# A change to a kernel

A Trainium2 kernel in raw Bass. Each change is traced through the code before it is run; then its result is given, and at the end why.

## The inputs

From the reference program:

~~~python
kernel_name = 'mk_adaln_attn_ffn_d1_seqx_r4_7b1700'
~~~

The reference program's inputs, by name, type and shape:

~~~text
x: float32 [64, 64, 256]
itok_B_0_2: int32 [64]
L0_cond_Wi0: float32 [5, 256, 1024]
L0_cond_Wi1: float32 [5, 256, 1024]
L0_cond_Wo: float32 [5, 1024, 256]
L0_cond_sWi0: float32 [256, 1024]
L0_cond_sWi1: float32 [256, 1024]
L0_cond_sWo: float32 [1024, 256]
L0_cond_g0: float32 [512, 256]
L0_cond_g1: float32 [256, 2]
L0_attn_Wq: float32 [256, 256]
L0_attn_bq: float32 [256]
L0_attn_Wk: float32 [256, 256]
L0_attn_bk: float32 [256]
L0_attn_Wv: float32 [256, 256]
L0_attn_bv: float32 [256]
L0_attn_Wo: float32 [256, 256]
L0_attn_bo: float32 [256]
L0_cond2_expert_wi: float32 [4, 256, 1024]
L0_cond2_expert_wo: float32 [4, 1024, 256]
L0_cond2_share_wi: float32 [3, 256, 1024]
L0_cond2_share_wo: float32 [3, 1024, 256]
L0_cond2_gate_vecs: float32 [3, 4]
L0_cond2_gate_w1: float32 [1024, 256]
L0_cond2_gate_w2: float32 [256, 4]
L0_ffn_rW1: float32 [256, 1024]
L0_ffn_rb1: float32 [1024]
L0_ffn_rW2: float32 [1024, 1024]
L0_ffn_rb2: float32 [1024]
L0_ffn_rW3: float32 [1024, 8]
L0_ffn_rb3: float32 [8]
L0_ffn_eW1: float32 [8, 256, 1024]
L0_ffn_eb1: float32 [8, 1024]
L0_ffn_eW2: float32 [8, 1024, 256]
L0_ffn_eb2: float32 [8, 256]
~~~

## The kernel

This version passes the check below. Parts that the changes do not touch are left out, as marked.

~~~python
import numpy as np
import concourse.bass as bass
from concourse import mybir
from contextlib import ExitStack
F32, F16, BF16, I32, U32 = (mybir.dt.float32, mybir.dt.float16, mybir.dt.bfloat16,
                            mybir.dt.int32, mybir.dt.uint32)
ALU = mybir.AluOpType
ACT = mybir.ActivationFunctionType
AX = mybir.AxisListType
ds = bass.ds
B, S, D, F = 64, 64, 256, 1024
NT = B * S
KC, FC = D // 128, F // 128
H, HD = 16, 16
TYPES, E2 = 3, 4
NE, CAP = 8, int(S / 8 * 1.25)
GB = 4
CH = GB * S
NCH = (B + TYPES * (GB - 1)) // GB
NTP = NT + CH
# ... lines 21 to 24 left out
NA = B // GB
# ... lines 26 to 28 left out
SX, SW = 4.0, 64.0
SH = SX * SW
SO = SH * SW
SY, SA = 16.0, 16.0
SQ = SY * SA
SZ = 8.0
SR = SZ * SW
SEO, SCW = 64.0, 16.0
MASKED = -1e30
C_SHARE = (0, 1, 2)
C_EXP = 3
E_SHARE = ((12, 13), (1, 2), (11, 14))
E_EXP = 3
ATTN_W = 0
# ... lines 43 to 48 left out
def build(nc, a):
    ctx = ExitStack()
    with ctx:
# ... lines 52 to 58 left out
        xh = sb("xh", [128, 2, KC, NTP], F16)
        wstage = sb("wstage", [128, 2, MAT], F32)
        misc = sb("misc", [128, 6656], F32)
        row = sb("row", [128, 128], F32)
        pidx = sb("pidx", [128, 1], F32)
        ident = sb("ident", [128, 128], F32)
# ... lines 65 to 69 left out
        head_mask = sb("head_mask", [128, 8], F32)
# ... lines 71 to 73 left out
        small = sb("small", [128, 232], F32)
        gate_in = sb("gate_in", [128, 4, KC, B + GB], F32)
        gates = sb("gates", [128, B, 4], F32)
        bias = sb("bias", [128, 8 + 16 + 64], F32)
# ... lines 78 to 81 left out
        ps = ctx.enter_context(nc.psum_tensor("ps", [128, 8, 512], F32))
        def region(slot, nbytes, dt, at=0):
# ... lines 84 to 87 left out
        at = [0]
        def attn_buf(nbytes, dt):
            v = region(ATTN_WORK, nbytes, dt, at[0])
            at[0] += nbytes
            assert at[0] <= 8 * SLOT * 2
            return v
        ex = attn_buf(2048, F32).rearrange("p (k n) -> p k n", k=KC)
        sh = attn_buf(2048, F32).rearrange("p (k n) -> p k n", k=KC)
        xin = attn_buf(2048, F32).rearrange("p (k n) -> p k n", k=KC)
        x1 = attn_buf(2048, F32).rearrange("p (k n) -> p k n", k=KC)
# ... lines 98 to 104 stand in the diff
        oh_ = attn_buf(2048, F16).rearrange("p (h k n) -> p h k n", h=2, k=KC)
        def vp(r, j):
            return ps[:, 6 + r, :].rearrange("p (g c) -> p g c", c=2 * HD)[:, :, j * HD:(j + 1) * HD]
        def vb(part, r, j):
# ... lines 109 to 111 left out
        sm = small[:, 32:64].rearrange("p (r n) -> p r n", r=2)
        rs = small[:, 64:96].rearrange("p (r n) -> p r n", r=2)
        h1 = region(H1_SLOT, 16384, F16).rearrange("p (f h n) -> p f h n", f=FC, h=2)
        h2 = region(H2_SLOT, 16384, F16).rearrange("p (f h n) -> p f h n", f=FC, h=2)
        zsrc = region(ZSRC_SLOT, 8192, F32).rearrange("p (j k n) -> p j k n", j=4, k=KC)
# ... lines 117 to 138 left out
        ebf = misc[:, 1024:2048].bitcast(F16).rearrange("p (u b h n) -> p u b h n", u=2, b=2, h=2)
        x1f = misc[:, 2560:3072].rearrange("p (u k n) -> p u k n", u=2, k=KC)
        yo = misc[:, 3072:3584].rearrange("p (u b k n) -> p u b k n", u=2, b=2, k=KC)
        ab = bias[:, 0:8].rearrange("p (w k) -> p w k", w=4)
# ... lines 143 to 148 stand in the diff
        starts, nchunks = small[:, 216:219], small[:, 220:223]
        gsum, tmp3 = small[:, 224:227], small[:, 228:231]
# ... lines 151 to 159 left out
        T_START, T_OFFC, T_OFFE, T_POS, T_PERM = 0, 20, 40, 64, 84
        cshare_d = scratch("cshare_d", [128, KC, NTP], F32)
        cexp_d = scratch("cexp_d", [128, KC, NTP], F32)
        x1_d = scratch("x1_d", [128, KC, NT], F32)
        src_d = [scratch(f"src{j}_d", [128, KC, NTP], F32) for j in range(4)]
        eout_d = scratch("eout_d", [NE * PER_E, 2 * D], F16)
        s = {n: sem(n) for n in (
            "iotas", "dve", "small_in", "bias_in", "type_oh", "order_mm", "batch_oh", "perm_mm", "pexp",
# ... lines 168 to 174 stand in the diff
            "w3_in", "w3",
            "oh", "pos_mm", "ssub", "sexp", "slot_oh", "zt_mm", "zt", "dp_mm", "xe_hi", "xe_lo", "ct_mm", "ct",
            "eb1", "eb2_in", "eb2", "m_mm", "m_t", "m_hi", "m_lo", "m_out", "ev", "eo_hi", "eo_lo", "eo_st0", "eo_st1", "eo_st2", "eo_st3",
            "fin_in0", "fin_in1", "fin_mm", "fin", "fin_st0", "fin_st1")}
        class FfnPass:
            def __init__(self, name, iters, n, gated, dynamic, two_experts, slots, need_w, out_d, feat):
# ... lines 181 to 184 left out
                self.l1, self.hi, self.h, self.l2, self.ev, self.feat_done, self.st = (
                    sem(f"{name}_{x}") for x in ("l1", "hi", "hidden", "l2", "evac", "feat", "store"))
# ... lines 187 to 201 left out
        ce = FfnPass("ce", NCH // 2, CH, True, True, False, C_EXP, 12, cexp_d, 0)
        es = [FfnPass(f"s{j}", B // 16, 512, False, False, False, E_SHARE[j], 14 + (0, 3, 5)[j], src_d[1 + j], 1 + j)
# ... lines 204 to 206 left out
        def before(p):
            return {"ce": cs, "s1": es[0], "s2": es[1], "ee": es[2]}.get(p.name)
        def w16(slot, part, col, width=128):
# ... lines 210 to 215 stand in the diff
            nc.gpsimd.iota(row[:, :], [[1, 128]], base=0, channel_multiplier=0,
                           allow_small_or_imprecise_dtypes=True).then_inc(s["iotas"], 1)
            nc.gpsimd.iota(pidx[:, :], [[1, 1]], base=0, channel_multiplier=1,
                           allow_small_or_imprecise_dtypes=True).then_inc(s["iotas"], 1)
            loads = [(a["c_swi0"], 0, SW, None), (a["c_swi1"], 1, SW, None), (a["c_swo"], 2, SW, None)]
# ... lines 221 to 232 left out
            loads += [(a["m_w1"][0], MOE_W[0][0], SW, (es[2].l2, 2 * es[2].iters)), (a["m_w2"][0], MOE_W[0][1], SW, None)]
            for e in range(1, NE):
                wait = (s["slot_oh"], 1) if e == 1 else (s["m_out"], 2 * (e - 1))
# ... lines 236 to 243 stand in the diff
                        pool.wait_ge(s["w_ready"], i)
                    fetch(i + 1)
                if wait is not None:
                    pool.wait_ge(*wait)
                st = wstage[:, i % 2, :]
                hi, lo = (arena[:, slot * SLOT + h * MAT:slot * SLOT + (h + 1) * MAT] for h in (0, 1))
                nc.gpsimd.tensor_scalar(st, st, scale, None, ALU.mult).then_inc(s["wchain"], 1)
                pool.wait_ge(s["wchain"], 2 * i + 1)
# ... lines 252 to 257 stand in the diff
            sp.dma_start(gate_vec, a["gv"].partition_broadcast(128)).then_inc(s["small_in"], 16)
            sp.dma_start(bias[:, :], a["bias"]).then_inc(s["bias_in"], 16)
# ... lines 260 to 264 left out
            def x_group(g, u, fresh=False):
# ... lines 266 to 268 left out
                for j in range(8):
                    load_x(xf[:, u, :, j * S:(j + 1) * S], g * 16 + (8 * u + j)).then_inc(s[f"x_in{u}"], 16)
            def stores(p):
                def store(i, half, n):
# ... lines 273 to 278 left out
                    sp.dma_start(p.out_d[:, :, ds(first, p.n)], outb[:, :, 0:p.n]).then_inc(p.st, 16)
# ... lines 280 to 306 left out
            def exsh(c):
                sp.dma_start(ex, cexp_d[:, :, ds(c * CH, CH)]).then_inc(s["exsh_in"], 16)
                sp.dma_start(sh, cshare_d[:, :, ds(c * CH, CH)]).then_inc(s["exsh_in"], 16)
# ... lines 310 to 325 stand in the diff
            sp.dma_start(misc[:, 4608:6656], a["e_g1"]).then_inc(s["gw_in"], 16)
            sp.dma_start(misc[:, 1024:1032], a["e_g2"]).then_inc(s["gw_in"], 16)
            sp.dma_start(misc[:, 2560:2624], a["r_w3"]).then_inc(s["w3_in"], 16)
            def z_load(k):
                for j in range(4):
                    sp.dma_start(zsrc[:, j, :, :], src_d[j][:, :, ds(k * CH, CH)]).then_inc(s["z_in"], 16)
# ... lines 332 to 344 left out
            with sp.Fori(0, NP // 2) as half_t:
                t = half_t * 2
                for u in range(2):
                    sp.wait_ge(s["fin"], t + (u + 1))
                    sp.wait_ge(s["tables"], 1)
                    for b2 in range(2):
                        b = sp.value_load(tbl[0:1, ds(t * 2 + (2 * u + b2 + T_PERM), 1)], min_val=0, max_val=B - 1)
                        sp.dma_start(a["out"][ds(b, 1)].rearrange("b p (k n) -> p (b k) n", k=KC),
                                     yo[:, u, b2, :, :]).then_inc(s[f"fin_st{u}"], 16)
# ... lines 354 to 356 left out
        def _(pe):
            mm = nc.tensor.matmul
            pe.wait_ge(s["type_oh"], 1)
            mm(ps[:, 0, 0:TYPES], ones[0:B, :], type_oh, start=True, stop=True)
            mm(ps[0:B, 1, 0:TYPES], upper[0:B, 0:B], type_oh, start=True, stop=True).then_inc(s["order_mm"], 1)
            pe.wait_ge(s["batch_oh"], 1)
            mm(ps[0:1, 2, 0:B], pidx[0:B, 0:1], batch_oh, start=True, stop=True).then_inc(s["perm_mm"], 1)
            def ffn(p):
                pe.wait_ge(s["w_ready"], p.need_w)
                if p is cs:
                    pe.wait_ge(s["tables"], 1)
# ... lines 368 to 374 stand in the diff
                def at_chunk(i, half):
                    if not p.dynamic:
                        return 0, (i * 2 + half) * 512
# ... lines 378 to 382 left out
                def weight(off, half, matrix, part, col):
# ... lines 384 to 386 left out
                    return arena[:, ds(off + base, 128)]
                def first(i, st, place):
                    half, f = divmod(st, FC)
# ... lines 390 to 395 stand in the diff
                            for n, (wp, xp) in enumerate(SPLIT):
                                last = mm(ps[:, bank, col:col + p.n], weight(off, half, g, wp, k * F + f * 128),
                                          xh[:, xp, k, ds(start, p.n)],
                                          start=(k == 0 and n == 0), stop=(k == KC - 1 and n == 2))
                    last.then_inc(p.l1, 1)
                def second(i, st, place):
# ... lines 402 to 407 stand in the diff
                            last = mm(ps[:, 4 + 2 * half + m, 0:p.n],
                                      weight(place[0], half, 2 if p.gated else 1, wp, f * D + m * 128),
                                      hid[:, st % 4, hp, 0:p.n], start=(f == 0 and n == 0),
                                      stop=(f == FC - 1 and n == 2))
                    if f == FC - 1:
                        last.then_inc(p.l2, 1)
# ... lines 414 to 450 left out
            def wide_products(dst, w, m, data):
                for k in range(KC):
                    for j, (wp, xp) in enumerate(SPLIT):
                        last = mm(dst, w16(ATTN_W, wp, (w * KC + k) * D + m * 128), data(xp, k),
                                  start=(k == 0 and j == 0), stop=(k == KC - 1 and j == 2))
# ... lines 456 to 494 stand in the diff
                                last = mm(ps[:, 6 + b // 2, (b % 2) * D:(b % 2 + 1) * D],
                                          yd[:, yp, k, b, :, :].rearrange("p r n -> p (r n)"),
                                          w16(ATTN_W, wp, (2 * KC + k) * D, D),
# ... lines 498 to 521 stand in the diff
            with pe.Fori(2, NA) as c:
                attn(c, True, True)
            attn(NA, False, True)
# ... lines 525 to 608 left out
            def expert_in(e, par, st):
                half, f = divmod(st, FC)
# ... lines 611 to 619 left out
            def expert_out(e, par, st):
                half, f = divmod(st, FC)
# ... lines 622 to 668 left out
        def _(act):
            fn = nc.scalar.activation
# ... lines 671 to 678 left out
            def ffn(p):
                def hidden(i, st):
                    act.wait_ge(p.l1, i * 16 + (st + 1))
                    bank, col = p.bank(st, 0)
# ... lines 683 to 688 left out
                def evacuate(i, half):
# ... lines 690 to 692 left out
                    if p.two_experts:
                        if half == 0:
# ... lines 695 to 697 left out
                            fn(outb[:, :, 0:p.n], ps[:, 4:6, 0:p.n], ACT.Copy,
                               scale=wab[:, 0, ds(i, 1)]).then_inc(p.ev, 1)
                        return
                    if not (isinstance(i, int) and i == 0 and half == 0):
                        act.wait_ge(p.st, i * 32 + 16 * half)
                    fn(outb[:, :, 0:p.n], ps[:, 4 + 2 * half:6 + 2 * half, 0:p.n], ACT.Copy,
                       scale=1 / SO).then_inc(p.ev, 1)
# ... lines 705 to 718 left out
            def gate(turn):
                act.wait_ge(s["gsub"], turn)
                fn(gates[:, :, 0:2 * turn], gates[:, :, 0:2 * turn], ACT.Exp).then_inc(s["gexp"], 1)
            ffn(cs)
            ffn(ce)
            gate(1)
            def y_parts(c):
# ... lines 726 to 754 stand in the diff
                    last.then_inc(s["o_hi"], 1)
                if new:
                    act.wait_ge(s["v_mm"], c + 1)
                    for r in range(2):
                        for j in range(2):
# ... lines 760 to 777 stand in the diff
            gate(2)
            def z_parts(k):
                act.wait_ge(s["z_sum"], k + 1)
                act.wait_ge(ee.l2, 2 * ee.iters)
                fn(xh[:, 0, :, ds(k * CH, CH)], zsrc[:, 0, :, :], ACT.Copy, scale=SZ).then_inc(s["z_hi"], 1)
            def rhidden(c, st, fresh):
                act.wait_ge(s["r_mm"], c * 16 + (st + 1))
                if st < FC:
                    src, dst, b_, scale = ps[:, st % 4, :], h1[:, st, 0, :], rb1[:, st:st + 1], 1.0
                else:
                    fo = st - FC
                    src, dst, b_, scale = ps[:, 4 + fo % 2, :], h2[:, fo, 0, :], rb2[:, fo:fo + 1], 1 / SW
# ... lines 790 to 792 left out
                fn(dst, src, ACT.Relu, bias=b_, scale=scale).then_inc(s["r_hi"], 1)
# ... lines 794 to 819 left out
            def ehidden(e, st):
                half, f = divmod(st, FC)
# ... lines 822 to 867 left out
        def _(dve):
            v = nc.vector
            links = [0]
            def link(ins):
                ins.then_inc(s["dve"], 1)
                links[0] += 1
                dve.wait_ge(s["dve"], links[0])
# ... lines 875 to 898 left out
            p0, p1, start, typ, t_ = (scr[:, 96 + 20 * j:116 + 20 * j] for j in range(5))
# ... lines 900 to 917 left out
            def x_group(g, u):
                dve.wait_ge(s["x_hi"], g + 1)
                v.scalar_tensor_tensor(xh[:, 1, :, ds(g * 512, 512)], xf[:, u, :, :], SX, xh[:, 0, :, ds(g * 512, 512)],
                                       ALU.mult, ALU.subtract).then_inc(s["x_lo"], 1)
# ... lines 922 to 942 left out
            link(v.scalar_tensor_tensor(gsum[:, 0:1], half_mask[:, 1:2], -64.0, pidx[:, 0:1], ALU.mult, ALU.add))
            link(v.tensor_scalar(scr[:, 0:64], row[:, 0:64], gsum[:, 0:1], MASKED, ALU.is_gt, ALU.mult))
            v.tensor_copy(causal[:, :, :], scr[:, 0:64].unsqueeze(1).to_broadcast([128, 8, S]))
# ... lines 946 to 952 stand in the diff
            def ffn(p):
                def hidden(i, st):
                    bank, col = p.bank(st, 1 if p.gated else 0)
                    src, n = ps[:, bank, col:col + p.n], i * 16 + (st + 1)
                    if p.gated:
# ... lines 958 to 960 left out
                        v.tensor_tensor(hid[:, st % 4, 1, 0:p.n], p.fbuf(st), hid[:, st % 4, 0, 0:p.n],
                                        ALU.subtract).then_inc(p.h, 1)
                    else:
                        dve.wait_ge(p.hi, n)
                        v.scalar_tensor_tensor(hid[:, st % 4, 1, 0:p.n], src, 0.0, hid[:, st % 4, 0, 0:p.n],
                                               ALU.max, ALU.subtract).then_inc(p.h, 1)
                def evacuate(i, half):
                    if p.two_experts:
                        if half == 0:
                            return
                        dve.wait_ge(p.l2, i * 2 + 2)
                        dve.wait_ge(p.ev, i * 2 + 1)
                        v.scalar_tensor_tensor(outb[:, :, 0:p.n], ps[:, 6:8, 0:p.n], wab[:, 1, ds(i, 1)],
                                               outb[:, :, 0:p.n], ALU.mult, ALU.add).then_inc(p.ev, 1)
                        dve.wait_ge(p.ev, i * 2 + 2)
                    else:
                        dve.wait_ge(p.ev, i * 2 + (half + 1))
                    nb = p.n // S
                    if p.dynamic:
                        c = i if p.two_experts else i * 2 + half
                        b0 = dve.value_load(tbl[0:1, ds(c + T_POS, 1)], min_val=0, max_val=B)
                    else:
                        b0 = (i * 2 + half) * nb
# ... lines 984 to 998 left out
            def gate(n_out, turn):
# ... lines 1000 to 1011 left out
                v.tensor_tensor(g, logits, over_j, ALU.subtract).then_inc(s["gsub"], 1)
# ... lines 1013 to 1015 left out
                link(v.tensor_tensor(g, g, over_j, ALU.mult))
                dve.sem_inc(s["gates"], 1)
# ... lines 1018 to 1042 stand in the diff
                v.reduce_max(mx[:, r, :], sc, AX.X).then_inc(s["mx"], 1)
# ... lines 1044 to 1087 stand in the diff
                        last = v.scalar_tensor_tensor(oh_[:, 1, m, :], ps[:, 4, m * CH:(m + 1) * CH], ab[:, 2, m:m + 1],
                                                      oh_[:, 0, m, :], ALU.add, ALU.subtract)
                    last.then_inc(s["o_lo"], 1)
                if new:
                    dve.wait_ge(s["v_hi"], c + 1)
                    for r in range(2):
                        for j in range(2):
# ... lines 1095 to 1120 stand in the diff
            gate(4, 2)
            dve.wait_ge(s["w3_in"], 16)
            raw = misc[:, 2560:2624].rearrange("p (f e) -> p f e", f=FC)
            link(v.tensor_scalar(w3[:, 0, :, :], raw, SW, None, ALU.mult))
            v.scalar_tensor_tensor(w3[:, 1, :, :], raw, SW, w3[:, 0, :, :], ALU.mult, ALU.subtract).then_inc(s["w3"], 1)
# ... lines 1126 to 1132 stand in the diff
                                zsrc[:, 0:2, :, :].rearrange("p j k n -> p j (k n)"),
                                zsrc[:, 2:4, :, :].rearrange("p j k n -> p j (k n)"), ALU.add).then_inc(s["zchain"], 1)
                dve.wait_ge(s["zchain"], k * 2 + 2)
                v.tensor_tensor(zsrc[:, 0, :, :], zsrc[:, 0, :, :], zsrc[:, 1, :, :], ALU.add).then_inc(s["z_sum"], 1)
                dve.wait_ge(s["z_hi"], k + 1)
                cols = ds(k * CH, CH)
                v.scalar_tensor_tensor(xh[:, 1, :, cols], zsrc[:, 0, :, :], SZ, xh[:, 0, :, cols],
                                       ALU.mult, ALU.subtract).then_inc(s["z_lo"], 1)
            def logits(c):
                dve.wait_ge(s["l_mm"], c + 1)
                v.scalar_tensor_tensor(logit[:, ds(c * 4, 4), :], ps[:, 6, 0:4 * NE].rearrange("p (t e) -> p t e", t=4),
                                       1 / (SR * SW), rb3.unsqueeze(1).to_broadcast([128, 4, NE]),
                                       ALU.mult, ALU.add).then_inc(s["logit"], 1)
            def router(c, previous, more):
                for st in range(16):
                    dve.wait_ge(s["r_hi"], c * 16 + (st + 1))
                    dst = h1[:, st, :, :] if st < FC else h2[:, st - FC, :, :]
                    v.tensor_tensor(dst[:, 1, :], gt[:, (st % 2) * 512:(st % 2 + 1) * 512], dst[:, 0, :],
                                    ALU.subtract).then_inc(s["r_lo"], 1)
# ... lines 1152 to 1254 left out
def kernel(**inputs):
# ... lines 1256 to 1258 left out
    def rows(w):
        *lead, r, n = w.shape
        return np.ascontiguousarray(np.moveaxis(w.reshape(*lead, r // 128, 128, n), -2, -3)).reshape(*lead, 128, -1)
    def cols(b):
# ... lines 1263 to 1291 left out
~~~

## The check

Each version is built for the chip and then run in the instruction-level simulator with its race detector on. The run must end, and the outputs must be finite and agree with the reference within bounds. A version can fail by a data race, a semaphore race, a deadlock, NaN or inf, wrong values, a read of memory that it has not written, or a refusal by the build. The simulator fills memory that was never written with NaN and refuses most reads of bytes that still belong to an earlier tile.

## Change 1, to the kernel above

~~~diff
--- before.py
+++ after.py
@@ -98,7 +98,7 @@
         yd = attn_buf(4096, F16).rearrange("p (h k b r n) -> p h k b r n", h=2, k=KC, b=GB, r=2)
         qh = attn_buf(2048, F16).rearrange("p (h k n) -> p h k n", h=2, k=KC)
         kh = attn_buf(2048, F16).rearrange("p (h k n) -> p h k n", h=2, k=KC)
-        kbd = attn_buf(16384, F16).rearrange("p (h m b n) -> p h m b n", h=2, m=KC, b=GB)
+        kbd = attn_buf(4096, F16).rearrange("p (h m b j n) -> p h m b j n", h=2, m=KC, b=GB, j=2)
         vbd = attn_buf(4096, F16).rearrange("p (h b c) -> p h b c", h=2, b=GB)
         prob = attn_buf(8192, F32).rearrange("p (r n) -> p r n", r=2)
         pt = attn_buf(8192, F16).rearrange("p (r h n) -> p r h n", r=2, h=2)
@@ -143,6 +143,7 @@
         rb1, rb2 = bias[:, 8:16], bias[:, 16:24]
         eb1 = bias[:, 24:88]
         rb3 = small[:, 96:104]
+        pair_mask = small[:, 112:114]
         eb1_now = small[:, 104:112]
         itok_i, itok_f, rank = small[0:B, 192:193].bitcast(I32), small[0:B, 193:194], small[0:B, 194:195]
         gate_vec, type_oh, cnt = small[:, 196:208], small[0:B, 208:211], small[:, 212:215]
@@ -168,7 +169,7 @@
             "tables", "consts",
             "w_in", "wchain", "w_ready", "x_in0", "x_in1", "x_hi", "x_lo",
             "gw_in", "grep", "ghid_mm", "ghid", "glog_mm", "gsub", "gexp", "gates",
-            "exsh_in", "y_mul", "y_sum", "y_hi", "y_lo", "y_dup", "qk_mm", "qk_hi", "qk_lo", "kbd", "s_mm",
+            "exsh_in", "y_mul", "y_sum", "y_hi", "y_lo", "qk_mm", "qk_hi", "qk_lo", "kbd", "s_mm",
             "mx", "sub", "exp", "norm", "p_ready", "t_mm", "pt_hi", "pt_lo", "pv_mm", "o_hi", "o_lo",
             "v_mm", "v_hi", "v_lo", "wo_mm", "xin_in", "xb", "x1", "x1_hi", "x1_lo", "x1_out",
             "z_in", "zchain", "z_sum", "z_hi", "z_lo", "r_mm", "r_t", "r_hi", "r_lo", "l_mm", "logit",
@@ -210,6 +211,13 @@
             lo = slot * SLOT + part * MAT + col
             return arena[:, lo:lo + width]
         SPLIT = ((0, 0), (0, 1), (1, 0))
+        y_twice = ex.rearrange("p k (b n) -> p (k b) n", b=GB).unsqueeze(2).to_broadcast([128, KC * GB, 2, S])
+        def heads(x):
+            return x.rearrange("p (h n) -> p h n", h=H)
+        def weighted(engine, buf, b0, nb, j):
+            b4 = buf.rearrange("p k (b n) -> p k b n", b=nb)
+            g = gates[:, ds(b0, nb), j:j + 1].rearrange("p b j -> p (b j)").unsqueeze(1).unsqueeze(3)
+            return engine.tensor_tensor(b4, b4, g.to_broadcast([128, KC, nb, S]), ALU.mult)
         block = ctx.enter_context(nc.Block())
         @block.gpsimd
         def _(pool):
@@ -236,8 +244,8 @@
                 loads += [(a["m_w1"][e], MOE_W[e % 2][0], SW, wait), (a["m_w2"][e], MOE_W[e % 2][1], SW, None)]
             def fetch(i):
                 pool.dma_start(wstage[:, i % 2, :], loads[i][0]).then_inc(s["w_in"], 16)
-            fetch(0)
-            for i, (_, slot, scale, wait) in enumerate(loads):
+            def cut_up(i):
+                _, slot, scale, wait = loads[i]
                 pool.wait_ge(s["w_in"], 16 * (i + 1))
                 if i + 1 < len(loads):
                     if i >= 1:
@@ -252,6 +260,32 @@
                 nc.gpsimd.tensor_copy(hi, st).then_inc(s["wchain"], 1)
                 pool.wait_ge(s["wchain"], 2 * i + 2)
                 nc.gpsimd.tensor_tensor(lo, st, hi, ALU.subtract).then_inc(s["w_ready"], 1)
+            fetch(0)
+            for i in range(17):
+                cut_up(i)
+            def y_make(c):
+                pool.wait_ge(s["exsh_in"], c * 32 + 32)
+                weighted(nc.gpsimd, ex, c * GB, GB, 0)
+                weighted(nc.gpsimd, sh, c * GB, GB, 1).then_inc(s["y_mul"], 1)
+                pool.wait_ge(s["y_mul"], c + 1)
+                nc.gpsimd.tensor_tensor(ex, ex, sh, ALU.add).then_inc(s["y_sum"], 1)
+            def normalise(c, r):
+                pool.wait_ge(s["norm"], c * 4 + (2 * r - 2))
+                p_ = heads(prob[:, r, :])
+                nc.gpsimd.tensor_tensor(p_, p_, rs[:, r, :].unsqueeze(2).to_broadcast([128, H, S]),
+                                        ALU.mult).then_inc(s["p_ready"], 1)
+            pool.wait_ge(s["gates"], 1)
+            y_make(0)
+            y_make(1)
+            with pool.Fori(1, NA - 1) as c:
+                y_make(c + 1)
+                normalise(c, 0)
+                normalise(c, 1)
+            for c in (NA - 1, NA):
+                normalise(c, 0)
+                normalise(c, 1)
+            for i in range(17, len(loads)):
+                cut_up(i)
         @block.sync
         def _(sp):
             sp.dma_start(itok_i, a["itok"]).then_inc(s["small_in"], 16)
@@ -310,16 +344,23 @@
             def xin_load(c):
                 for j in range(GB):
                     load_x(xin[:, :, j * S:(j + 1) * S], c * GB + j).then_inc(s["xin_in"], 16)
+            def x1_store(c):
+                sp.wait_ge(s["x1_lo"], c + 1)
+                sp.dma_start(x1_d[:, :, ds(c * CH, CH)], x1).then_inc(s["x1_out"], 16)
             exsh(0)
             xin_load(0)
-            with sp.Fori(0, NA - 1) as c:
-                sp.wait_ge(s["y_lo"], c + 1)
-                exsh(c + 1)
-                sp.wait_ge(s["x1_lo"], c + 1)
-                sp.dma_start(x1_d[:, :, ds(c * CH, CH)], x1).then_inc(s["x1_out"], 16)
-                xin_load(c + 1)
-            sp.wait_ge(s["x1_lo"], NA)
-            sp.dma_start(x1_d[:, :, NT - CH:NT], x1).then_inc(s["x1_out"], 16)
+            for c in range(1, 4):
+                sp.wait_ge(s["y_lo"], c)
+                exsh(c)
+            with sp.Fori(2, NA - 2) as c:
+                x1_store(c - 2)
+                xin_load(c - 1)
+                sp.wait_ge(s["y_lo"], c + 2)
+                exsh(c + 2)
+            for c in range(NA - 2, NA + 2):
+                x1_store(c - 2)
+                if c - 1 < NA:
+                    xin_load(c - 1)
             for p in es + [ee]:
                 stores(p)
             sp.wait_ge(s["gates"], 1)
@@ -368,7 +409,7 @@
                 if p is ce:
                     pe.wait_ge(s["consts"], 1)
                 if p is es[0]:
-                    pe.wait_ge(s["x1_lo"], NA)
+                    pe.wait_ge(s["pt_lo"], 4 * NA)
                 prev = before(p)
                 if prev is not None:
                     pe.wait_ge(prev.ev, prev.nev)
@@ -390,6 +431,8 @@
                     off, start = place
                     if p is cs and f == 0:
                         pe.wait_ge(s["x_lo"], i * 2 + (half + 1))
+                    if p is es[0] and f == 0:
+                        pe.wait_ge(s["x1_lo"], i * 4 + (2 * half + 2))
                     for g in range(2 if p.gated else 1):
                         bank, col = p.bank(st, g)
                         for k in range(KC):
@@ -402,6 +445,8 @@
                     half, f = divmod(st, FC)
                     if f == 0 and not (isinstance(i, int) and i == 0):
                         pe.wait_ge(p.ev, i * 2 + (half - 1))
+                    if p is es[0] and isinstance(i, int) and i == 0 and st == 0:
+                        pe.wait_ge(s["x1"], NA)
                     pe.wait_ge(p.h, i * 16 + (st + 1))
                     for m in range(2):
                         for n, (wp, hp) in enumerate(SPLIT):
@@ -456,39 +501,16 @@
                 return last
             def attn(c, new, old):
                 if new:
-                    pe.wait_ge(s["y_dup"], c + 1)
-                    if not isinstance(c, int) or c >= 2:
-                        pe.wait_ge(s["x1"], c - 1)
+                    pe.wait_ge(s["y_lo"], c + 1)
                     for w in range(2):
+                        if w == 1 and (not isinstance(c, int) or c >= 2):
+                            pe.wait_ge(s["x1"], c - 1)
                         for m in range(2):
                             last = wide_products(ps[:, 4 + w, m * CH:(m + 1) * CH], w, m,
                                                  lambda xp, k: yd[:, xp, k, :, 0, :])
-                    last.then_inc(s["qk_mm"], 1)
-                if old:
-                    pe.wait_ge(s["v_lo"], c)
-                    for r in range(2):
-                        pe.wait_ge(s["p_ready"], c * 2 + (r - 1))
-                        for hb in range(2):
-                            if r == 1:
-                                pe.wait_ge(s["pt_lo"], c * 4 + (hb - 3))
-                            for q in range(4):
-                                hp = hb * 4 + q
-                                last = nc.tensor.transpose(ps[:, 6 + hb, q * 128:(q + 1) * 128],
-                                                           prob[:, r, hp * 128:(hp + 1) * 128], ident[:, :])
-                            last.then_inc(s["t_mm"], 1)
-                    if new:
-                        pe.wait_ge(s["qk_lo"], c + 1)
-                    pe.wait_ge(s["pt_lo"], c * 4)
-                    for b in range(GB):
-                        r, b2 = divmod(b, 2)
-                        for hp in range(8):
-                            o, n0 = 32 * (hp % 4), (hp // 4) * CH + b * S
-                            for j, (vp, pp) in enumerate(SPLIT):
-                                col = hp * 128 + b2 * S
-                                last = mm(ps[o:o + 32, 4, n0:n0 + S], vbd[:, vp, b, hp * 32:(hp + 1) * 32],
-                                          pt[:, r, pp, col:col + S], start=(j == 0), stop=(j == 2))
-                    last.then_inc(s["pv_mm"], 1)
-                if new:
+                        last.then_inc(s["qk_mm"], 1)
+                    if old:
+                        pe.wait_ge(s["v_lo"], c)
                     for b in range(GB):
                         for k in range(KC):
                             for j, (yp, wp) in enumerate(SPLIT):
@@ -498,24 +520,54 @@
                                           start=(k == 0 and j == 0), stop=(k == KC - 1 and j == 2))
                     last.then_inc(s["v_mm"], 1)
                 if old:
-                    pe.wait_ge(s["o_lo"], c)
-                    if not new:
-                        pe.wait_ge(s["x1"], c - 1)
-                    for m in range(2):
-                        last = wide_products(ps[:, 5, m * CH:(m + 1) * CH], 3, m, lambda xp, k: oh_[:, xp, k, :])
-                    last.then_inc(s["wo_mm"], 1)
+                    for r in range(2):
+                        pe.wait_ge(s["p_ready"], c * 2 + (r - 1))
+                        for hb in range(2):
+                            for q in range(4):
+                                hp = hb * 4 + q
+                                last = nc.tensor.transpose(ps[:, 2 * r + hb, q * 128:(q + 1) * 128],
+                                                           prob[:, r, hp * 128:(hp + 1) * 128], ident[:, :])
+                            last.then_inc(s["t_mm"], 1)
+                    if new:
+                        pe.wait_ge(s["qk_lo"], c * 2 + 1)
+                    else:
+                        pe.wait_ge(s["v_lo"], c)
+                    for b in range(GB):
+                        r, b2 = divmod(b, 2)
+                        if b2 == 0:
+                            pe.wait_ge(s["pt_lo"], c * 4 + (2 * r - 2))
+                        for hp in range(8):
+                            o, n0 = 32 * (hp % 4), (hp // 4) * CH + b * S
+                            for j, (vp, pp) in enumerate(SPLIT):
+                                col = hp * 128 + b2 * S
+                                last = mm(ps[o:o + 32, 4, n0:n0 + S], vbd[:, vp, b, hp * 32:(hp + 1) * 32],
+                                          pt[:, r, pp, col:col + S], start=(j == 0), stop=(j == 2))
+                    last.then_inc(s["pv_mm"], 1)
                 if new:
                     pe.wait_ge(s["kbd"], c + 1)
                     for r in range(2):
                         for m in range(2):
                             for b2 in range(2):
                                 b = 2 * r + b2
-                                for j, (kp, qp) in enumerate(SPLIT):
-                                    mm(ps[b2 * 64:b2 * 64 + 64, 2 * r + m, :], qh[:, qp, m, b * S:(b + 1) * S],
-                                       kbd[:, kp, m, b, :], start=(j == 0), stop=False, skip_group_check=True)
+                                for g in range(4):
+                                    rows = slice(32 * g, 32 * g + 32)
+                                    for j, (kp, qp) in enumerate(SPLIT):
+                                        mm(ps[b2 * 64:b2 * 64 + 64, 2 * r + m, g * 128:(g + 1) * 128],
+                                           qh[rows, qp, m, b * S:(b + 1) * S],
+                                           kbd[rows, kp, m, b, :, :].rearrange("p j n -> p (j n)"),
+                                           start=(j == 0), stop=False, skip_group_check=True)
                             last = mm(ps[:, 2 * r + m, :], identb[:, :], causal[:, :, :].rearrange("p h n -> p (h n)"),
                                       start=False, stop=True, skip_group_check=True)
                         last.then_inc(s["s_mm"], 1)
+                if old:
+                    pe.wait_ge(s["o_lo"], c)
+                    if new:
+                        pe.wait_ge(s["qk_lo"], c * 2 + 2)
+                    else:
+                        pe.wait_ge(s["x1"], c - 1)
+                    for m in range(2):
+                        last = wide_products(ps[:, 5, m * CH:(m + 1) * CH], 3, m, lambda xp, k: oh_[:, xp, k, :])
+                    last.then_inc(s["wo_mm"], 1)
             pe.wait_ge(s["w_ready"], 15)
             attn(0, True, False)
             attn(1, True, True)
@@ -726,29 +778,32 @@
                 act.wait_ge(s["y_sum"], c + 1)
                 if not isinstance(c, int) or c > 0:
                     act.wait_ge(s["v_mm"], c)
-                fn(yd[:, 0, :, :, 0, :], ex.rearrange("p k (b n) -> p k b n", b=GB), ACT.Copy,
+                fn(yd[:, 0, :, :, :, :].rearrange("p k b r n -> p (k b) r n"), y_twice, ACT.Copy,
                    scale=SY).then_inc(s["y_hi"], 1)
-            def attn(c, new, old, more):
+            def attn(c, new, old, fin, more):
                 if old:
                     for r in range(2):
                         act.wait_ge(s["sub"], c * 2 + (r - 1))
                         fn(prob[:, r, :], prob[:, r, :], ACT.Exp, scale=0.25 / (SQ * SQ)).then_inc(s["exp"], 1)
+                if fin:
+                    act.wait_ge(s["x1"], c - 1)
+                    act.wait_ge(ce.l2, 2 * ce.iters)
+                    fn(xh[:, 0, :, ds((c - 2) * CH, CH)], x1, ACT.Copy, scale=SX).then_inc(s["x1_hi"], 1)
                 if new:
-                    act.wait_ge(s["qk_mm"], c + 1)
                     for w, dst in enumerate((qh, kh)):
+                        act.wait_ge(s["qk_mm"], c * 2 + (w + 1))
                         for m in range(KC):
                             last = fn(dst[:, 0, m, :], ps[:, 4 + w, m * CH:(m + 1) * CH], ACT.Identity,
                                       bias=ab[:, w, m:m + 1])
-                    last.then_inc(s["qk_hi"], 1)
+                        last.then_inc(s["qk_hi"], 1)
+                if more:
+                    y_parts(c + 1)
                 if old:
                     for r in range(2):
                         for hb in range(2):
                             act.wait_ge(s["t_mm"], c * 4 + (2 * r + hb - 3))
-                            fn(pt[:, r, 0, hb * 512:(hb + 1) * 512], ps[:, 6 + hb, :], ACT.Copy).then_inc(s["pt_hi"], 1)
-                    act.wait_ge(s["xin_in"], c * 64)
-                    for k in range(KC):
-                        last = fn(xin[:, k, :], xin[:, k, :], ACT.Identity, bias=ab[:, 3, k:k + 1])
-                    last.then_inc(s["xb"], 1)
+                            fn(pt[:, r, 0, hb * 512:(hb + 1) * 512], ps[:, 2 * r + hb, :], ACT.Copy
+                               ).then_inc(s["pt_hi"], 1)
                     act.wait_ge(s["pv_mm"], c)
                     for m in range(KC):
                         last = fn(oh_[:, 0, m, :], ps[:, 4, m * CH:(m + 1) * CH], ACT.Identity, bias=ab[:, 2, m:m + 1])
@@ -760,18 +815,18 @@
                             last = fn(vb(0, r, j), vp(r, j), ACT.Copy, scale=half_mask[:, j:j + 1])
                     last.then_inc(s["v_hi"], 1)
                 if old:
-                    act.wait_ge(s["x1"], c)
-                    act.wait_ge(ce.l2, 2 * ce.iters)
-                    fn(xh[:, 0, :, ds((c - 1) * CH, CH)], x1, ACT.Copy, scale=SX).then_inc(s["x1_hi"], 1)
-                if more:
-                    y_parts(c + 1)
+                    act.wait_ge(s["xin_in"], c * 64)
+                    for k in range(KC):
+                        last = fn(xin[:, k, :], xin[:, k, :], ACT.Identity, bias=ab[:, 3, k:k + 1])
+                    last.then_inc(s["xb"], 1)
             y_parts(0)
-            attn(0, True, False, True)
-            attn(1, True, True, True)
+            attn(0, True, False, False, True)
+            attn(1, True, True, False, True)
             with act.Fori(2, NA - 1) as c:
-                attn(c, True, True, True)
-            attn(NA - 1, True, True, False)
-            attn(NA, False, True, False)
+                attn(c, True, True, True, True)
+            attn(NA - 1, True, True, True, False)
+            attn(NA, False, True, True, False)
+            attn(NA + 1, False, False, True, False)
             for p in es:
                 ffn(p)
             ffn(ee)
@@ -946,7 +1001,8 @@
             link(v.tensor_scalar(t_[:, 0:8], row[:, 0:8], float(HD), pidx[:, 0:1], ALU.mult, ALU.subtract))
             v.tensor_scalar(typ[:, 0:8], t_[:, 0:8], -float(HD), None, ALU.is_gt)
             link(v.tensor_scalar(t_[:, 0:8], t_[:, 0:8], 0.0, None, ALU.is_le))
-            v.tensor_tensor(head_mask[:, :], t_[:, 0:8], typ[:, 0:8], ALU.mult)
+            link(v.tensor_tensor(head_mask[:, :], t_[:, 0:8], typ[:, 0:8], ALU.mult))
+            v.reduce_sum(pair_mask, head_mask[:, :].rearrange("p (g j) -> p j g", j=2), AX.X)
             dve.wait_ge(s["bias_in"], 32)
             v.tensor_scalar(bias[:, 0:6], bias[:, 0:6], SQ, None, ALU.mult)
             v.tensor_scalar(bias[:, 8:88], bias[:, 8:88], SR, None, ALU.mult).then_inc(s["consts"], 1)
@@ -1018,25 +1074,13 @@
             ffn(cs)
             ffn(ce)
             gate(2, 1)
-            def weighted(buf, b0, nb, j):
-                b4 = buf.rearrange("p k (b n) -> p k b n", b=nb)
-                g = gates[:, ds(b0, nb), j:j + 1].rearrange("p b j -> p (b j)").unsqueeze(1).unsqueeze(3)
-                return v.tensor_tensor(b4, b4, g.to_broadcast([128, KC, nb, S]), ALU.mult)
-            def y_make(c):
-                dve.wait_ge(s["exsh_in"], c * 32 + 32)
-                weighted(ex, c * GB, GB, 0)
-                weighted(sh, c * GB, GB, 1).then_inc(s["y_mul"], 1)
-                dve.wait_ge(s["y_mul"], c + 1)
-                v.tensor_tensor(ex, ex, sh, ALU.add).then_inc(s["y_sum"], 1)
+            def y_low(c):
                 dve.wait_ge(s["y_hi"], c + 1)
-                kb = lambda x: x.rearrange("p k b n -> p (k b) n")
-                v.scalar_tensor_tensor(kb(yd[:, 1, :, :, 0, :]), ex.rearrange("p k (b n) -> p (k b) n", b=GB), SY,
-                                       kb(yd[:, 0, :, :, 0, :]), ALU.mult, ALU.subtract).then_inc(s["y_lo"], 1)
-                v.tensor_copy(kb(yd[:, 0, :, :, 1, :]), kb(yd[:, 0, :, :, 0, :]))
-                dve.wait_ge(s["y_lo"], c + 1)
-                v.tensor_copy(kb(yd[:, 1, :, :, 1, :]), kb(yd[:, 1, :, :, 0, :])).then_inc(s["y_dup"], 1)
-            def heads(x):
-                return x.rearrange("p (h n) -> p h n", h=H)
+                two = yd[:, :, :, :, :, :].rearrange("p h k b r n -> p h (k b) r n")
+                for twice in range(2):
+                    last = v.scalar_tensor_tensor(two[:, 1, :, twice, :], ex.rearrange("p k (b n) -> p (k b) n", b=GB), SY,
+                                                  two[:, 0, :, twice, :], ALU.mult, ALU.subtract)
+                last.then_inc(s["y_lo"], 1)
             def softmax_shift(c, r):
                 dve.wait_ge(s["s_mm"], c * 2 + (r - 1))
                 sc = ps[:, 2 * r:2 * r + 2, :].rearrange("p a (h n) -> p (a h) n", n=S)
@@ -1044,44 +1088,56 @@
                 dve.wait_ge(s["mx"], c * 2 + (r - 1))
                 v.tensor_tensor(heads(prob[:, r, :]), sc, mx[:, r, :].unsqueeze(2).to_broadcast([128, H, S]),
                                 ALU.subtract).then_inc(s["sub"], 1)
-            def softmax_norm(c, r):
+            def softmax_sum(c, r):
                 dve.wait_ge(s["exp"], c * 2 + (r - 1))
-                p_ = heads(prob[:, r, :])
-                v.reduce_sum(sm[:, r, :], p_, AX.X).then_inc(s["norm"], 1)
+                v.reduce_sum(sm[:, r, :], heads(prob[:, r, :]), AX.X).then_inc(s["norm"], 1)
                 dve.wait_ge(s["norm"], c * 4 + (2 * r - 3))
                 v.reciprocal(rs[:, r, :], sm[:, r, :]).then_inc(s["norm"], 1)
-                dve.wait_ge(s["norm"], c * 4 + (2 * r - 2))
-                v.tensor_tensor(p_, p_, rs[:, r, :].unsqueeze(2).to_broadcast([128, H, S]),
-                                ALU.mult).then_inc(s["p_ready"], 1)
-            def attn(c, new, old, more):
+            def qk_low(c, w, dst):
+                dve.wait_ge(s["qk_hi"], c * 2 + (w + 1))
+                for m in range(KC):
+                    last = v.scalar_tensor_tensor(dst[:, 1, m, :], ps[:, 4 + w, m * CH:(m + 1) * CH],
+                                                  ab[:, w, m:m + 1], dst[:, 0, m, :], ALU.add, ALU.subtract)
+                last.then_inc(s["qk_lo"], 1)
+            def attn(c, new, old, fin, more):
                 if old:
                     softmax_shift(c, 0)
                     softmax_shift(c, 1)
+                if fin:
+                    dve.wait_ge(s["wo_mm"], c - 1)
+                    dve.wait_ge(s["xb"], c - 1)
+                    if not isinstance(c, int) or c >= 3:
+                        dve.wait_ge(s["x1_lo"], c - 2)
+                        dve.wait_ge(s["x1_out"], c * 16 - 32)
+                    v.scalar_tensor_tensor(x1.rearrange("p k n -> p (k n)"), ps[:, 5, :], 1 / (SQ * SA),
+                                           xin.rearrange("p k n -> p (k n)"), ALU.mult, ALU.add).then_inc(s["x1"], 1)
+                if old:
+                    softmax_sum(c, 0)
+                if fin:
+                    dve.wait_ge(s["x1_hi"], c - 1)
+                    cols = ds((c - 2) * CH, CH)
+                    v.scalar_tensor_tensor(xh[:, 1, :, cols], x1, SX, xh[:, 0, :, cols],
+                                           ALU.mult, ALU.subtract).then_inc(s["x1_lo"], 1)
                 if new:
-                    dve.wait_ge(s["qk_hi"], c + 1)
-                    for w, dst in enumerate((qh, kh)):
-                        for m in range(KC):
-                            last = v.scalar_tensor_tensor(dst[:, 1, m, :], ps[:, 4 + w, m * CH:(m + 1) * CH],
-                                                          ab[:, w, m:m + 1], dst[:, 0, m, :], ALU.add, ALU.subtract)
-                    last.then_inc(s["qk_lo"], 1)
+                    qk_low(c, 0, qh)
                 if old:
-                    softmax_norm(c, 0)
-                    softmax_norm(c, 1)
+                    softmax_sum(c, 1)
                 if new:
-                    dve.wait_ge(s["qk_lo"], c + 1)
-                    for part in range(2):
-                        for m in range(KC):
-                            for h in range(8):
-                                last = v.tensor_scalar(kbd[:, part, m, :, h * S:(h + 1) * S],
-                                                       kh[:, part, m, :].rearrange("p (b n) -> p b n", b=GB),
-                                                       head_mask[:, h:h + 1], None, ALU.mult)
+                    qk_low(c, 1, kh)
+                    dve.wait_ge(s["qk_lo"], c * 2 + 2)
+                    for j in range(2):
+                        last = v.tensor_scalar(kbd.rearrange("p h m b j n -> p (h m b) j n")[:, :, j, :],
+                                               kh.rearrange("p h k (b n) -> p (h k b) n", b=GB),
+                                               pair_mask[:, j:j + 1], None, ALU.mult)
                     last.then_inc(s["kbd"], 1)
+                if more:
+                    y_low(c + 1)
                 if old:
                     for r in range(2):
                         for hb in range(2):
                             dve.wait_ge(s["pt_hi"], c * 4 + (2 * r + hb - 3))
                             cols = slice(hb * 512, (hb + 1) * 512)
-                            v.tensor_tensor(pt[:, r, 1, cols], ps[:, 6 + hb, :], pt[:, r, 0, cols],
+                            v.tensor_tensor(pt[:, r, 1, cols], ps[:, 2 * r + hb, :], pt[:, r, 0, cols],
                                             ALU.subtract).then_inc(s["pt_lo"], 1)
                     dve.wait_ge(s["o_hi"], c)
                     for m in range(KC):
@@ -1095,26 +1151,14 @@
                             last = v.scalar_tensor_tensor(vb(1, r, j), vp(r, j), half_mask[:, j:j + 1], vb(0, r, j),
                                                           ALU.mult, ALU.subtract)
                     last.then_inc(s["v_lo"], 1)
-                if old:
-                    dve.wait_ge(s["wo_mm"], c)
-                    dve.wait_ge(s["xb"], c)
-                    if not isinstance(c, int) or c >= 2:
-                        dve.wait_ge(s["x1_out"], c * 16 - 16)
-                    v.scalar_tensor_tensor(x1.rearrange("p k n -> p (k n)"), ps[:, 5, :], 1 / (SQ * SA),
-                                           xin.rearrange("p k n -> p (k n)"), ALU.mult, ALU.add).then_inc(s["x1"], 1)
-                    dve.wait_ge(s["x1_hi"], c)
-                    cols = ds((c - 1) * CH, CH)
-                    v.scalar_tensor_tensor(xh[:, 1, :, cols], x1, SX, xh[:, 0, :, cols],
-                                           ALU.mult, ALU.subtract).then_inc(s["x1_lo"], 1)
-                if more:
-                    y_make(c + 1)
-            y_make(0)
-            attn(0, True, False, True)
-            attn(1, True, True, True)
+            y_low(0)
+            attn(0, True, False, False, True)
+            attn(1, True, True, False, True)
             with dve.Fori(2, NA - 1) as c:
-                attn(c, True, True, True)
-            attn(NA - 1, True, True, False)
-            attn(NA, False, True, False)
+                attn(c, True, True, True, True)
+            attn(NA - 1, True, True, True, False)
+            attn(NA, False, True, True, False)
+            attn(NA + 1, False, False, True, False)
             for p in es:
                 ffn(p)
             ffn(ee)
@@ -1126,7 +1170,7 @@
             def z_make(k):
                 dve.wait_ge(s["z_in"], k * 64 + 64)
                 for j in range(4):
-                    last = weighted(zsrc[:, j, :, :], k * GB, GB, j)
+                    last = weighted(v, zsrc[:, j, :, :], k * GB, GB, j)
                 last.then_inc(s["zchain"], 1)
                 dve.wait_ge(s["zchain"], k * 2 + 1)
                 v.tensor_tensor(zsrc[:, 0:2, :, :].rearrange("p j k n -> p j (k n)"),
~~~

### Trace

1. Hunks in order.
- `kbd` shrinks from 16384 to 4096 bytes, with a pair axis `j`. `pair_mask = small[:, 112:114]` is new. `y_dup` is removed.
- `y_twice`, `heads` and `weighted` become shared helpers.
- Pool: `cut_up` runs for 17 loads, then `y_make` and `normalise`, then the other loads.
- SP: `exsh` runs further ahead, and `x1_store` is moved.
- PE, FFN: new waits for `es[0]`.
- PE, attention: `qk_mm` rises twice per chunk; the V products move first; transposes go to banks `2 * r + hb`; scores split into four 32-row groups; the output projection goes last.
- ACT and DVE: matching reorder, with a `fin` stage one trip later.
- DVE constants: `pair_mask` by `reduce_sum`.

2. Space and masks. `attn_buf` only loses 12288 bytes, so it fits. `pair_mask` lies outside `eb1_now` (104:112), `rs` and the 192+ names. Lines 117 to 138 are left out, so another use of columns 112:114 cannot be seen. `head_mask[p,h]` is 1 for `h == p // 16`. It is linked before the sum over `g`, so `pair_mask[p,j]` is 1 where `(p // 16) % 2 == j`, which is correct.

3. Is `yd` complete without `y_dup`? ACT writes both `r` copies as `[128, 8, 2, 64]` from `y_twice`, and `k` and `b` merge (strides 512 and 128 in `yd`, 256 and 64 in `ex`). `y_low` writes the low part for `twice` 0 and 1, then increments `y_lo`. PE waits `y_lo >= c + 1`. The overwrite for chunk c+1 waits `v_mm >= c + 1`, which follows the Q, K and V reads.

4. `ex` and `sh` on Pool. `y_make(0)` needs `exsh_in` 32. `exsh(1)` waits `y_lo >= 1`, and `y_make(1)` needs 64. With NA = 16, `Fori(1, 15)` makes chunks 2 to 15. SP issues exsh 1, 2, 3, then 4 to 15 from `Fori(2, 14)`. `exsh(4)` waits `y_lo >= 4`, given by `y_low(3)` in DVE trip 2, and DVE trip 2 needs nothing later from SP. Each count has one load pair in flight. `sh` is last read by the add before `y_sum`. The operands are SBUF fp32, which Pool may read.

5. Normalisation counts. At c=1, r=0: the sum gives `norm` 1, the reciprocal 2, and Pool waits 4-2 = 2. At r=1: 3, 4, wait 4. `p_ready` becomes 1 and 2, and PE waits `c*2 + r - 1` = 1 and 2. At c=16 the last `norm` is 64 and `p_ready` 32. Rewriting `prob` and `rs` next trip follows `s_mm`, which PE issues after transposes that waited on `p_ready`.

6. Does `vbd` lose its protection now that V comes before PV? ACT waits `pv_mm >= c` for `oh_` before it reaches `v_mm` and `vb`. DVE waits `o_hi >= c` and `v_hi`. Both writes follow the PV reads.

7. PSUM reuse.
- Banks 0 to 3: transposes of r=0 follow `p_ready`, hence `sub`, the last score reader. New scores come after PV, which waited `pt_lo >= 4c`.
- Bank 4: Q for c follows PE's `o_lo >= c-1` wait of the trip before; PV waits `qk_lo >= 2c+1`.
- Bank 5: K waits `x1 >= c-1`; the projection waits `qk_lo >= 2c+2`.
- Banks 6 and 7: V waits `v_lo >= c`.

8. The delayed `fin`. At c=2, DVE needs `wo_mm` 1 and `xb` 1, both from trip 1. At c=3 it needs `x1_lo` 1 and `x1_out` 16, the store of chunk 0 in SP trip 2. ACT's `xin_in` 128 in trip 2 comes from `xin_load(1)`, issued after `x1_lo` 1. At c=17 it needs `wo_mm` 16. SP's tail stores 12 to 15 and loads xin 13 to 15. No cycle appears. For `es[0]`, `x1_lo >= 4i + 2half + 2` covers 512 columns as two 256-column chunks, and its first `second` waits `x1 >= 16`.

9. Pool weights: `attn` waits `w_ready` 15, and 17 are cut first. The waits on loads 15 and 16 are left out, so that point stays open. The s1 need of 17 agrees with the split.

10. Score layout. Rows 32g to 32g+31 hold heads 2g and 2g+1. `kbd[rows, ..., j, n]` keeps the heads of parity j, and output column `g*128 + j*64 + n` is `(2g+j)*64 + n`. Values and positions of each product are right.

11. Do the start flags suit four groups in one bank? Take r=0, m=0, b2=0: bank 0, partitions 0 to 63. The matmuls are:
- g=0: columns 0:128, start, then two accumulating matmuls. Bits 0:128 are set.
- g=1: columns 128:256, again `start=(j == 0)`.

As the Trainium skill's PSUM page states, a `first_mm` matmul clears the written bits over the whole 2 KiB bank on the quadrants it writes, keeping the data. So the g=1 start clears bits 0:128. The g=2 start clears 128:256 and g=3 clears 256:384. After g=3, only columns 384:512 have their bits set.

12. Does something still accumulate there? Yes: `mm(ps[:, 2 * r + m, :], identb[:, :], causal...)` with `start=False` spans all 512 columns. Where the bit is clear it overwrites, so columns 0:384 become the causal mask alone; only 384:512 get score plus mask. The b2=1 matmuls touch the other two quadrants and go through the same sequence. The removed form had one start per b2 across 512 columns, leaving every bit set. `skip_group_check=True` only names a check to skip; the bits still act.

13. Effect: six of each eight heads have zero scores at allowed positions and -1e30 at masked ones. Softmax stays finite, since the diagonal is allowed, and becomes uniform over allowed keys. The same happens in all four score banks on every chunk. Attention output, `x1` and all later passes change.

14. A second concern is row tiles. The g matmuls use row groups 0, 32, 64 and 96 into one bank and the same quadrants, back to back. The tensor engine page says matmuls in distinct row groups overlap, and the PSUM page says two such writes into one bank and quadrant collide. No wait separates them. Whether the race detector compares two accesses of one engine's queue is not shown; on the chip this is a hazard possible beside the certain loss in step 12.

15. Weighing: the pipeline waits hold wherever printed. The cleared bits act on every schedule and give finite wrong scores. The row-tile collision ranks second, as it depends on overlap and on its being modelled. The forecast is wrong values.

Verdict before the run: it gives wrong values (chance of passing: 12 in 100).

### Result

The version failed with a data race.

~~~text
PsumBankConflict: PSUM bank conflict (core 0): PE WRITE(ps) and the earlier PE WRITE(ps) both use PSUM bank 0, partitions 0-31, and nothing orders them: the earlier instruction is PE instruction #3810 and engine PE is only synchronized with PE instructions through #3783. PSUM collision: two Tensor Engine matmuls from different row tiles (stationary operands at SBUF partitions 0 and 32, tiling mode 32x64) write the same PSUM bank quadrant (partitions 0-63 and 0-63) without ordering. The PE array runs different row tiles of one tiling mode concurrently; on trn2 this is NRT error 1004 (PSUM_COLLISION) at 4 or more fp32 columns per matmul and silently wrong sums at 1-2 columns.
Prior Instruction I-7990 :  PE Matmult out=[dt.float32@ps_set:[[4096, 64], [1, 128]]] in=[dt.float16@arena_set+21504:[[61440, 32], [1, 128]], dt.float16@arena_set+18432:[[61440, 32], [1, 64]]] start_tensor_calc=False stop_tensor_calc=False tile_size=(32, 64) tile_position=(0, 0) 
Current Instruction I-7991 :  PE Matmult out=[dt.float32@ps_set+128:[[4096, 64], [1, 128]]] in=[dt.float16@arena_set+1986560:[[61440, 32], [1, 128]], dt.float16@arena_set+1984512:[[61440, 32], [1, 64]]] start_tensor_calc=True stop_tensor_calc=False tile_size=(32, 64) tile_position=(32, 0) 
~~~

## Trying a fix

Step 14: PE I-7990 (rows 0, columns 0:128) and I-7991 (rows 32, columns 128:256) write bank 0, partitions 0-63, unordered. A repair needs a completion wait wherever the row tile changes in a bank, plus one start per half bank, because step 11's clearing would otherwise remain.

~~~diff
--- before.py
+++ after.py
@@ -170,5 +170,5 @@
             "w_in", "wchain", "w_ready", "x_in0", "x_in1", "x_hi", "x_lo",
             "gw_in", "grep", "ghid_mm", "ghid", "glog_mm", "gsub", "gexp", "gates",
-            "exsh_in", "y_mul", "y_sum", "y_hi", "y_lo", "qk_mm", "qk_hi", "qk_lo", "kbd", "s_mm",
+            "exsh_in", "y_mul", "y_sum", "y_hi", "y_lo", "qk_mm", "qk_hi", "qk_lo", "kbd", "s_tile", "s_mm",
             "mx", "sub", "exp", "norm", "p_ready", "t_mm", "pt_hi", "pt_lo", "pv_mm", "o_hi", "o_lo",
             "v_mm", "v_hi", "v_lo", "wo_mm", "xin_in", "xb", "x1", "x1_hi", "x1_lo", "x1_out",
@@ -547,14 +547,17 @@
                     pe.wait_ge(s["kbd"], c + 1)
                     for r in range(2):
+                        for g in range(4):
+                            rows = slice(32 * g, 32 * g + 32)
+                            for m in range(2):
+                                for b2 in range(2):
+                                    b = 2 * r + b2
+                                    for j, (kp, qp) in enumerate(SPLIT):
+                                        last = mm(ps[b2 * 64:b2 * 64 + 64, 2 * r + m, g * 128:(g + 1) * 128],
+                                                  qh[rows, qp, m, b * S:(b + 1) * S],
+                                                  kbd[rows, kp, m, b, :, :].rearrange("p j n -> p (j n)"),
+                                                  start=(g == 0 and j == 0), stop=False, skip_group_check=True)
+                            last.then_inc(s["s_tile"], 1)
+                            pe.wait_ge(s["s_tile"], c * 8 + (4 * r + g + 1))
                         for m in range(2):
-                            for b2 in range(2):
-                                b = 2 * r + b2
-                                for g in range(4):
-                                    rows = slice(32 * g, 32 * g + 32)
-                                    for j, (kp, qp) in enumerate(SPLIT):
-                                        mm(ps[b2 * 64:b2 * 64 + 64, 2 * r + m, g * 128:(g + 1) * 128],
-                                           qh[rows, qp, m, b * S:(b + 1) * S],
-                                           kbd[rows, kp, m, b, :, :].rearrange("p j n -> p (j n)"),
-                                           start=(j == 0), stop=False, skip_group_check=True)
                             last = mm(ps[:, 2 * r + m, :], identb[:, :], causal[:, :, :].rearrange("p h n -> p (h n)"),
                                       start=False, stop=True, skip_group_check=True)
~~~

Each row group's last matmul raises `s_tile`, and PE waits for it before the next group and before the mask matmul. Counts run from 1 to 128, eight per chunk. Only g=0, j=0 starts, so later groups overwrite clear columns and the mask adds to all 512. `s_tile` takes the place of the removed `y_dup`. The main risk is a hidden fault in the reordered pipeline, which the run had not reached. Chance of passing: 76 in 100.

The patched version passed the check.

The run confirms that the patched version passes; it was not run on a chip. The three waits between row groups cure the collision and give up overlap of different row tiles. The fourth, before the mask matmul, is not shown to be needed: the message speaks of "one tiling mode". "A repair needs a completion wait" is too strong: contracting all 128 rows per matmul also avoids it. No run tested the start change alone.

## Why change 1 failed

The deciding rule is in the message and in the Trainium skill's PSUM page: row tiles of one tiling mode may not write one bank × quadrant at once, TensorE queue order does not separate such writes, and software must. Disjoint columns do not help.

Before the change, `qh[:, qp, m, b * S:(b + 1) * S]` contracted all 128 rows, so these products had one row tile. A chip is harmed too: 128 columns per write means error 1004.

The trace in hindsight. Step 14 reached the cause but treated it as "a hazard possible beside the certain loss", and step 15 ranked it second because "it depends on overlap and on its being modelled". The printed code already decided it: distinct `rows`, one bank and quadrant, 128 columns, no wait between g=0 and g=1. The check lists a race detector, and a rule about ordering is met at the first g=1 matmul, before any score is read, so wrong values could not come first.

Steps 11 and 12 are sound by the PSUM page. The failing run stopped before their loss could reach a value, so no run shows it. The patched version does not have it: with `start=(g == 0 and j == 0)`, later groups find their bits clear, overwrite, and leave bits set over all 512 columns for the mask.

To carry over. When a matmul is split by slices of its contraction rows, list for each slice the row tile, PSUM bank and output quadrants. Two row tiles of one tiling mode on one bank × quadrant without an ordering wait or an explicit drain between them are a collision even at disjoint columns, and this is met before any value is compared.
